# A change to a kernel

A Trainium2 kernel in Tile. Each change is traced through the code before it is run; then its result is given, and at the end why.

## The inputs

The reference program's inputs, by name, type and shape:

~~~text
L0_attn_x: float32 [4, 1024, 128]
L0_attn_in_proj_w: float32 [128, 288]
L0_attn_conv_w: float32 [4, 1, 288]
L0_attn_conv_b: float32 [288]
L0_attn_theta: float32 [1, 1, 32, 4, 4]
L0_attn_decay_slopes: float32 [28]
L0_attn_anchor_slopes: float32 [4]
L0_attn_score_scale: float32 [32]
L0_attn_deriv_logits: float32 [3]
L0_attn_norm_scale: float32 [32]
L0_attn_W_re: float32 [16, 4]
L0_attn_W_im: float32 [16, 4]
L0_attn_out_proj_w: float32 [128, 128]
L0_ffn_weight: float32 [128, 128]
L0_ffn_bias: float32 [128]
L1_attn_A_real: float32 [128]
L1_attn_A_imag: float32 [128]
L1_attn_B: float32 [128, 128]
L1_attn_C: float32 [128, 128]
L1_ffn_router_w: float32 [16, 128]
L1_ffn_bias: float32 [16]
L1_ffn_gate_w: float32 [16, 128, 128]
L1_ffn_up_w: float32 [16, 128, 128]
L1_ffn_down_w: float32 [16, 128, 128]
L1_ffn_sh_gate_w: float32 [128, 256]
L1_ffn_sh_up_w: float32 [128, 256]
L1_ffn_sh_down_w: float32 [256, 128]
L2_attn_WQ_w: float32 [128, 128]
L2_attn_WQ_b: float32 [128]
L2_attn_WK_w: float32 [128, 128]
L2_attn_WK_b: float32 [128]
L2_attn_WV_w: float32 [128, 128]
L2_attn_WV_b: float32 [128]
L2_attn_Wo_w: float32 [128, 128]
L2_attn_Wo_b: float32 [128]
L2_ffn_gate_w: float32 [8, 128]
L2_ffn_w_gate: float32 [512, 128]
L2_ffn_w_up: float32 [512, 128]
L2_ffn_w_down: float32 [128, 512]
L2_ffn_A1: float32 [8, 16, 128]
L2_ffn_B1: float32 [8, 512, 16]
L2_ffn_A3: float32 [8, 16, 128]
L2_ffn_B3: float32 [8, 512, 16]
L2_ffn_A2: float32 [8, 16, 512]
L2_ffn_B2: float32 [8, 128, 16]
L3_attn_key: float32 [256, 4, 128]
L3_attn_value: float32 [256, 4, 128]
L3_attn_u_w: float32 [256, 128]
L3_attn_u_b: float32 [256]
L3_attn_v_w: float32 [256, 128]
L3_attn_v_b: float32 [256]
L3_attn_o_w: float32 [128, 256]
L3_attn_o_b: float32 [128]
L3_attn_pos: float32 [8, 255]
L3_attn_zero: float32 [8, 1]
L3_attn_neg: float32 [8, 255]
L3_ffn_router_w: float32 [32, 128]
L3_ffn_router_bias: float32 [32]
L3_ffn_gate_w: float32 [32, 128, 128]
L3_ffn_up_w: float32 [32, 128, 128]
L3_ffn_down_w: float32 [32, 128, 128]
L3_ffn_sgate_w: float32 [512, 128]
L3_ffn_sup_w: float32 [512, 128]
L3_ffn_sdown_w: float32 [128, 512]
~~~

## The kernel

This version passes the check below. Parts that the changes do not touch are left out, as marked.

~~~python
import itertools
import math
from contextlib import ExitStack
import numpy as np
import concourse.bass as bass
import concourse.tile as tile
from concourse import mybir
from concourse._compat import with_exitstack
F32 = mybir.dt.float32
I32 = mybir.dt.int32
U32 = mybir.dt.uint32
AF = mybir.ActivationFunctionType
# ... lines 13 to 16 left out
P = 128
B, L, D = 4, 1024, 128
NT = B * L // P
TB = L // P
BLK = 512
# ... lines 22 to 25 left out
QT = NT // NQT
QC = QT * P
VW = 16
KH, HC, MF, CK = 32, 4, 4, 4
# ... lines 30 to 32 left out
E2, F2, R2, K2 = 8, 512, 16, 2
# ... lines 34 to 53 left out
class Kernel:
    def __init__(self, ctx, tc, ins, out, cols, consts, rows):
# ... lines 56 to 102 left out
        for lay, ne, k in (("l1", E1, K1), ("l2", E2, K2), ("l3", E3, K3)):
            for pt in {"l1": self.both, "l2": self.by_rows, "l3": self.parts}[lay]:
                tl = -(-((pt.nt * P * k + (P - 1) * ne) // P) // 4) * 4
# ... lines 106 to 112 left out
    def pool(self, ctx, name, bufs=1, right=False, **kw):
# ... lines 114 to 119 left out
    def tile(self, pool, shape, tag, dt=F32, bufs=None):
        kw = {} if bufs is None else {"bufs": bufs}
        return pool.tile(shape, dt, tag=tag, name=f"{tag}_{next(self.count)}", **kw)
# ... lines 123 to 126 left out
    def mm(self, out, lhsT, rhs, start=True, stop=True):
        return self.nc.tensor.matmul(out, lhsT, rhs, start=start, stop=stop)
    def transposes(self, ps, dst, srcs, on_act=True, tag="tp"):
        nc = self.nc
        pt = self.tile(ps, [P, BLK], tag)
        n = len(srcs)
        for k, s in enumerate(srcs):
            nc.tensor.transpose(pt[:, k * P : (k + 1) * P], s, self.ident)
        if on_act:
            nc.scalar.copy(dst, pt[:, : n * P])
        else:
            nc.vector.tensor_copy(dst, pt[:, : n * P])
# ... lines 139 to 176 left out
    def turned(self, ps, t0, on_act=True, tag="tp"):
# ... lines 178 to 184 left out
    def queued(self, side):
        n = len(self.traced)
        got = next(side, None)
        behind = mybir.DependencyInfo(mybir.DependencyClass.NoSync, mybir.DependencyReason.DATA)
        for i in self.traced[n:]:
            if i.engine in self.latest:
                self.tc.add_manual_dep(i, self.latest[i.engine], behind, reason="queued behind")
        return got
    def mix(self, main, side, pace=1.0, drain=True):
        engines = (mybir.EngineType.PE, mybir.EngineType.Activation, mybir.EngineType.DVE, mybir.EngineType.Pool)
        due = 0.0
        while True:
            n = len(self.traced)
            got = next(main, None)
# ... lines 199 to 206 left out
        while drain and (got := self.queued(side)):
            yield got
    def l0_setup(self, ctx):
# ... lines 210 to 258 left out
        ds = c1("ds")
# ... lines 260 to 264 left out
        self.turn = self.tile(wp, [P, MF], "turn")
# ... lines 266 to 306 left out
    def l0_attn(self, qs):
# ... lines 308 to 310 left out
        with ExitStack() as ctx:
            bp, tp, psy = self.l0_bp, self.l0_tp, self.l0_psy
# ... lines 313 to 409 left out
    def quantize(self, tp, dst, src, nblk, apart=False):
# ... lines 411 to 434 left out
    def l0_weight(self):
        with ExitStack() as ctx:
            tp = self.pool(ctx, "l0wq", 1, right=True)
# ... lines 438 to 441 left out
    def l0_ffn(self, qs, beside=False):
        nc, tc, x = self.nc, self.tc, self.x
        with ExitStack() as ctx:
            tp = self.pool(ctx, "l0ft", 4, right=True)
# ... lines 446 to 448 left out
            for q in qs:
# ... lines 450 to 463 left out
                for g in range(2):
# ... lines 465 to 467 left out
                    if not beside:
                        self.mm(po, self.ident, lb.to_broadcast([P, 4, D]), True, False)
                    for k in range(4):
                        self.mm(po[:, k, :], xdT[:, k * P : (k + 1) * P], self.l0_wT, beside, beside or k == 3)
# ... lines 472 to 474 left out
                self.norm(self.quarter(q), by="dve" if beside else "act", on_act=not beside)
                yield (6.0,)
                for g in range(2):
                    self.turned(ps, t0 + g * 4, tag=tag("tp"))
                yield (4.0,)
    def l1_setup(self):
# ... lines 481 to 516 left out
        while n < TQ:
            t = self.tile(self.small, [P, TQ // 2], "cm", bufs=2)[:, :n]
            u = self.tile(self.small, [P, TQ // 2], "cm", bufs=2)[:, :n]
# ... lines 520 to 546 left out
    def l1_attn(self, qs, beside=False):
# ... lines 548 to 552 left out
        with ExitStack() as ctx:
            tp = self.pool(ctx, "l1t", 2, right=True)
            ps = self.side if beside else self.pool(ctx, "l1ps", 2, space=PSUM)
            tag = lambda t: "s" if beside else "pu" if t == "pu" else "po"
            for q in qs:
                pu = []
                for h in range(2):
                    z = self.tile(ps, [P, BLK], tag("pu"))
                    self.mm(z, self.l1_b, xT[:, q * QC + h * BLK : q * QC + (h + 1) * BLK])
                    pu.append(z.rearrange("p (b t) -> p b t", b=B // 2))
                g = []
                for r in range(2):
                    b = self.tile(tp, [P, QC], "b")
# ... lines 566 to 570 left out
                    s = self.tile(tp, [P, QC], f"g{r}")
# ... lines 572 to 589 left out
                for h in range(2):
                    po = self.tile(ps, [P, 4, D], tag("po"))
                    for k in range(4):
                        c = slice((h * 4 + k) * P, (h * 4 + k + 1) * P)
                        for r in range(2):
                            self.mm(po[:, k, :], g[r][:, c], self.l1_c[:, r, :], r == 0, r == 1)
# ... lines 596 to 598 left out
                self.norm(self.quarter(q), by="dve" if beside else "act", on_act=not beside)
                yield (6.0,)
                for h in range(2):
                    self.turned(ps, q * QT + h * 4, tag=tag("tp"))
                yield (4.0,)
    def logits(self, pl, wr, t0, nt):
        for t in range(nt):
            self.mm(pl[:, t, :], self.xT[:, (t0 + t) * P : (t0 + t + 1) * P], wr)
    def topk_mask(self, pool, s, nt, ne, k):
        nc, pad = self.nc, 8 - k
        sv = self.tile(pool, [P, nt, ne + pad], "sv")
        nc.vector.memset(sv[:, :, ne:], LOW)
        nc.vector.tensor_copy(sv[:, :, :ne], s)
        m8 = self.tile(pool, [P, nt, 8], "m8")
        for t in range(nt):
            nc.vector.max(m8[:, t, :], sv[:, t, :ne])
# ... lines 615 to 617 left out
        mask = self.tile(pool, [P, nt, ne], "mask")
        nc.vector.tensor_scalar(mask, sv[:, :, :ne], MARK, None, ALU.is_equal)
        return mask
    def softmax(self, pool, lg, nt, ne):
        nc = self.nc
        red = self.tile(pool, [P, nt], "red")
        bc = lambda a: a.unsqueeze(2).to_broadcast([P, nt, ne])
# ... lines 625 to 630 left out
    def weigh(self, pool, w, nt, ne, add, least, scale):
# ... lines 632 to 638 left out
        nc.vector.tensor_tensor(w, w, red.unsqueeze(2).to_broadcast([P, nt, ne]), ALU.mult)
    def glu(self, ps, hp, dst, wg, wu, blk):
        nc = self.nc
        c = slice(blk * BLK, (blk + 1) * BLK)
        pg = self.tile(ps, [P, BLK], "pg")
        self.mm(pg, wg, self.xT[:, c])
        pu = self.tile(ps, [P, BLK], "pu")
        self.mm(pu, wu, self.xT[:, c])
        sg = self.tile(hp, [P, BLK], "sg")
        nc.scalar.activation(sg, pg, AF.Silu)
        nc.vector.tensor_tensor(dst, sg, pu, ALU.mult)
    def down(self, ps, h, wd, nch):
        py = self.tile(ps, [P, 4, D], "py")
        for k in range(4):
            for c in range(nch):
                self.mm(py[:, k, :], h[:, c, k * P : (k + 1) * P], wd[:, c, :], c == 0, c == nch - 1)
        return py
    def l1_route(self, part):
# ... lines 657 to 659 left out
        with ExitStack() as ctx:
# ... lines 661 to 669 left out
            EG = E1 // NG1
            sg = s.rearrange("p t (g e) -> p (t g) e", e=EG)
# ... lines 672 to 674 left out
            tt(hi1, sg[:, :, 0], sg[:, :, 1], ALU.max)
            tt(lo1, sg[:, :, 0], sg[:, :, 1], ALU.min)
            tt(hi2, sg[:, :, 2], sg[:, :, 3], ALU.max)
            tt(lo2, sg[:, :, 2], sg[:, :, 3], ALU.min)
# ... lines 679 to 697 left out
            tt(sg, sg, em, ALU.mult)
            ts(em, em, 1.0, None, ALU.subtract)
            tt(sg, sg, em, ALU.add)
# ... lines 701 to 708 left out
    def l1_shared(self, part, ws=None):
        nc, x = self.nc, self.x
        with ExitStack() as ctx:
            cp = self.pool(ctx, "l1sc" + part.name)
            hp = self.pool(ctx, "l1sh" + part.name, 2)
            ps = self.pool(ctx, "l1sp" + part.name, 2, space=PSUM)
            swg, swu, swd = ws or (self.load(cp, self.ins["l1_sw" + k]) for k in "gud")
            for blk in range(part.t0 // 4, (part.t0 + part.nt) // 4):
                h = self.tile(hp, [P, 2, BLK], "hs")
                for c in range(2):
                    f = slice(c * P, (c + 1) * P)
                    self.glu(ps, hp, h[:, c, :], swg[:, f], swu[:, f], blk)
                py = self.down(ps, h, swd, 2)
                tl = slice(blk * 4, blk * 4 + 4)
                nc.vector.tensor_tensor(x[:, tl, :], py, x[:, tl, :], ALU.add)
                yield (5.5,)
    def l1_close(self, part, yp):
        nc, x = self.nc, self.x
        for q in range(part.q0, part.q0 + part.nq):
            yield from self.collect("l1", part, K1, yp, (q - part.q0) * QT, QT)
            self.norm(self.quarter(q))
            tl = slice(q * QT, (q + 1) * QT)
            nc.sync.dma_start(out=self.xsave[:, tl, :], in_=x[:, tl, :])
# ... lines 732 to 735 left out
    def l2_setup(self):
        nc, col, cst = self.nc, self.col, self.cst
        with ExitStack() as c2:
# ... lines 739 to 751 left out
            self.mm(ps[:, : 2 * D], cst["all1"], flat(sq), True, False)
            self.mm(ps[:, : 2 * D], cst["all1"], flat(bb), False, True)
# ... lines 754 to 767 left out
    def l2_logits(self, ps, t4, lg0, tag):
        pl = self.tile(ps, [P, BLK], tag)[:, : 4 * E2].rearrange("p (t e) -> p t e", e=E2)
        for k in range(4):
            self.mm(pl[:, k, :], t4[:, k * P : (k + 1) * P], self.l2_wr)
        self.nc.vector.tensor_copy(self.l2_lg[:, lg0 : lg0 + 4, :], pl)
    def l2_attn(self, hf):
# ... lines 774 to 777 left out
        with ExitStack() as low, ExitStack() as ctx:
# ... lines 779 to 786 left out
            tp = self.pool(low, "l2t", 2)
# ... lines 788 to 800 left out
            def prepare(b):
# ... lines 802 to 805 left out
                def project(dst, i, j):
                    pq = self.tile(ps_m, [P, BLK], "s")
                    self.mm(pq.rearrange("p (q t) -> p q t", q=2), w[:, i + j, :], xTv[:, b, 2 * hf : 2 * hf + 2, :])
                    t = rot[j] = self.tile(tp, [P, BLK], "rot")
# ... lines 810 to 819 left out
                def values():
                    pv = self.tile(ps_m, [P, BLK], "s")
                    for k in range(4):
                        t = tile_of(b, 4 * hf + k)
                        self.mm(pv[:, k * P : (k + 1) * P], xT[:, t * P : (t + 1) * P], w[:, 4, :])
# ... lines 825 to 838 left out
            def finish(b, oc):
                o = self.tile(tp, [P, 4, NH, DK], "o")
# ... lines 841 to 843 left out
                def turn(t):
                    ot = self.tile(ps_m, [P, HG, 4, 32], "s")
                    for m in range(HG):
                        nc.tensor.transpose(
                            ot[:, m].rearrange("p r c -> p (r c)"), oc[m][:, t * P : (t + 1) * P], self.ident
                        )
                    den = self.tile(self.small, [P, HG, 4], "den")
                    nc.vector.reciprocal(den, ot[:, :, :, DK])
                    nc.vector.tensor_tensor(
                        o[:, t].rearrange("p (r m) d -> p m r d", m=HG),
                        ot[:, :, :, 0:DK],
                        den.unsqueeze(3).to_broadcast([P, HG, 4, DK]),
                        ALU.mult,
                    )
                def back():
                    oT = made["oT"] = self.tile(tp, [P, BLK], "oT")
# ... lines 860 to 862 left out
                def out():
                    pv = self.tile(ps_m, [P, 4, D], "s")
                    for t in range(4):
                        self.mm(pv[:, t, :], made["oT"][:, t * P : (t + 1) * P], w[:, 5, :])
                    nc.vector.tensor_tensor(mine, pv.rearrange("p (q k) d -> p q k d", k=2), mine, ALU.add)
                    self.norm(tiles, by="dve")
                def routed():
                    made["t4"] = self.tile(tp, [P, BLK], "t4")
# ... lines 871 to 874 left out
                return [lambda t=t: turn(t) for t in range(4)] + [back, out, lambda: None, routed, logits]
# ... lines 876 to 900 left out
            def scores(u):
# ... lines 902 to 904 left out
                for m, jh, jp, cu, cq in pieces(u):
                    for r in (2, 0, 1, 3):
                        k = slice(32 * r, 32 * r + 32)
                        tc.keep_in_program_order(
                            self.mm(sc[r // 2][:, r % 2, cu], keys[jh][b][k, jp * P : (jp + 1) * P], qm[k, m, cq])
                        )
                scs[u] = sc
            def weights(u):
                sc = scs.pop(u)
# ... lines 914 to 927 left out
            def values_of(u, prs):
                b, i = u
                for n, (m, jh, jp, cu, cq) in enumerate(pieces(u)):
# ... lines 931 to 933 left out
                    for r in (2, 0, 1, 3):
                        c0 = (4 * r + m) * VW
                        tc.keep_in_program_order(
                            self.mm(
# ... lines 938 to 941 left out
                for m in [m for m in pos if ends[m][-1] == i]:
                    t = self.tile(tp, [P, BLK], "oc", bufs=5)
                    oc.append(t)
                    nc.scalar.copy(t, pos.pop(m))
# ... lines 946 to 952 left out
            def slot():
                nonlocal due
                due = min(due + rate, 1.5)
                if due >= 1.0 and todo and len(pos) < 2:
                    due -= 1.0
                    todo.pop(0)()
            for n, u in enumerate(units):
# ... lines 960 to 964 left out
                if n + 1 < len(units):
                    nxt = units[n + 1]
                    while nxt[0] != b and todo:
                        while len(pos) > 1:
                            values_of(*late.pop(0))
                        todo.pop(0)()
                    scores(nxt)
                slot()
                if len(late) > 1:
                    values_of(*late.pop(0))
# ... lines 975 to 979 left out
            values_of(*late.pop(0))
# ... lines 981 to 987 left out
    def l2_attn_general(self):
        nc, tc, x, xT, col, cst = self.nc, self.tc, self.x, self.xT, self.col, self.cst
        nc.sync.dma_start(out=x, in_=self.xsave)
        with ExitStack() as ctx:
            cp = ctx.enter_context(tc.tile_pool(name="l2gc", bufs=1))
            bp = ctx.enter_context(tc.tile_pool(name="l2gb", bufs=1))
            pp = ctx.enter_context(tc.tile_pool(name="l2gp", bufs=3))
            ps_s = ctx.enter_context(tc.tile_pool(name="l2gs", bufs=1, space=PSUM))
            ps_t = ctx.enter_context(tc.tile_pool(name="l2gt", bufs=1, space=PSUM))
            ps_o = ctx.enter_context(tc.tile_pool(name="l2go", bufs=1, space=PSUM))
# ... lines 998 to 1002 left out
            for b in range(B):
                qT = self.tile(bp, [P, L], "qT")
                kT = self.tile(bp, [P, L], "kT")
                for dst, i in ((qT, 0), (kT, 2)):
                    for hf in range(2):
                        c = slice(hf * BLK, (hf + 1) * BLK)
                        part = []
                        for j in range(2):
                            pq = self.tile(ps_t, [P, BLK], "tp")
                            self.mm(
# ... lines 1013 to 1026 left out
                for i in range(TB):
                    t = tile_of(b, i)
                    pv = self.tile(ps_o, [P, D], "pv")
                    self.mm(pv, xT[:, t * P : (t + 1) * P], w[:, 4, :])
# ... lines 1031 to 1036 left out
                for i in range(TB):
                    n = (i + 1) * P
                    po = self.tile(ps_o, [P, NH, DK + 1], "po")
                    for hd in range(NH):
                        r = slice(32 * (hd // 4), 32 * (hd // 4) + 32)
                        sc = self.tile(ps_s, [P, L], "sc")
                        for c0 in range(0, n, BLK):
                            c = slice(c0, min(n, c0 + BLK))
                            self.mm(sc[:, c], qT[r, i * P : (i + 1) * P], km[r, hd % 4, c])
# ... lines 1046 to 1052 left out
                        for j0 in range(0, i + 1, 4):
                            nj = min(4, i + 1 - j0)
                            pT = self.tile(pp, [P, BLK], "pT")
                            self.transposes(
                                ps_t, pT[:, : nj * P],
                                [pr[:, (j0 + j) * P : (j0 + j + 1) * P] for j in range(nj)],
                                on_act=(hd % 2 == 0),
                            )
                            for j in range(nj):
                                self.mm(
# ... lines 1063 to 1074 left out
                    self.mm(pv, oT, w[:, 5, :])
# ... lines 1076 to 1078 left out
            for hf in range(2):
                for b in range(B):
# ... lines 1081 to 1083 left out
                    self.transposes(ps_t, t4, tiles, on_act=False)
                    self.l2_logits(ps_t, t4, (hf * B + b) * 4, "tp")
    def positions(self, cp, name, mask, w, nt, ne, k):
        nc, ps = self.nc, self.side
        tt, ts = nc.vector.tensor_tensor, nc.vector.tensor_scalar
        n = nt * ne
        mk = mask.rearrange("p t e -> p (t e)")
        pt = self.tile(ps, [P, BLK], "s")[:, :n]
        self.mm(pt, self.cst["all1"], mk)
        by_e = lambda a: a.rearrange("p (t e) -> p e t", e=ne)
        tot = self.tile(cp, [P, ne, nt], "ptot")
        nc.vector.tensor_copy(tot, by_e(pt))
        keep = self.tile(cp, [P, ne, nt], "pkeep")
# ... lines 1097 to 1099 left out
        inc = self.tile(cp, [P, ne, nt], "pinc")
        nc.vector.tensor_tensor_scan(flat(inc), flat(keep), flat(tot), 0.0, ALU.mult, ALU.add)
        tl = self.tile(cp, [P, ne], "ptl")
        ts(tl, inc[:, :, nt - 1], 1.0 / P, 63.5 / P, ALU.mult, ALU.add)
        ts(tl, tl, RND, None, ALU.add)
        ts(tl, tl, RND, None, ALU.subtract)
        end = self.tile(cp, [P, ne], "pend")
        nc.vector.tensor_tensor_scan(end, self.ones[:, :ne], tl, 0.0, ALU.mult, ALU.add)
        base = self.tile(cp, [P, ne], "pbase")
        tt(base, end, tl, ALU.subtract)
        ts(base, base, float(P), 1.0, ALU.mult, ALU.add)
        tt(inc, inc, tot, ALU.subtract)
        tt(inc, inc, base.unsqueeze(2).to_broadcast([P, ne, nt]), ALU.add)
        pr = self.tile(ps, [P, BLK], "s")[:, :n]
        self.mm(pr, self.cst["before"], mk)
        pm = self.tile(cp, [P, nt, ne], "ppm")
        tt(pm, pr.rearrange("p (t e) -> p t e", e=ne), inc.rearrange("p e t -> p t e"), ALU.add)
        tt(pm, pm, mask, ALU.mult)
        m8 = self.tile(cp, [P, nt, 8], "pm8")
        for t in range(nt):
            nc.vector.max(m8[:, t, :], pm[:, t, :])
# ... lines 1121 to 1123 left out
        cmpt = self.tile(cp, [P, ne], "pcmp")
# ... lines 1125 to 1127 left out
        ts(eid, eid, float(ne - 1), None, ALU.min)
        pe = self.tile(ps, [P, BLK], "s")
        nc.tensor.transpose(pe[0:1, :P], eid, self.ident)
        ids = self.tile(self.routes, [1, P], f"ids{name}", I32)
        nc.vector.tensor_copy(ids, pe[0:1, :P])
        used = self.tile(self.routes, [1, 1], f"used{name}", I32)
        nc.vector.tensor_copy(used, end[0:1, ne - 1 : ne])
        wk = self.tile(self.routes, [P, nt, k], f"wk{name}")
        for i in range(k):
            eq = self.tile(cp, [P, nt, ne], "peq")
            tt(eq, pm, m8[:, :, i : i + 1].to_broadcast([P, nt, ne]), ALU.is_equal)
            tt(eq, eq, w, ALU.mult)
            nc.vector.tensor_reduce(wk[:, :, i], eq, AX.X, ALU.add)
        self.route[name] = [pos, wk, ids, [], used]
    def indirect(self, apart=(), **kw):
# ... lines 1143 to 1149 left out
        for o in [o for o in self.moved if o not in mine][-2:]:
            self.tc.add_manual_dep(ins.ins, o, behind, reason="queued behind")
# ... lines 1152 to 1173 left out
    def spaced(self, gen, *spacing):
        while True:
            self.spacing = spacing
            got = next(gen, None)
            self.spacing = None
            if got is None:
                return
            yield got
    def spread(self, lay, part, k):
        pos, _, _, done, _ = self.route[lay + part.name]
        rows = self.lists[lay, part.name][0]
        for t in range(part.nt):
            for i in range(k):
                ins = self.indirect(
                    apart=done,
                    out=rows, out_offset=bass.IndirectOffsetOnAxis(ap=pos[:, t, i : i + 1], axis=0),
                    in_=self.x[:, part.order[t], :], in_offset=None,
                )
                done.append(ins)
            yield (self.step * k,)
        self.listed.add(lay + part.name)
    def gathered(self, pool, rows, g, done, want):
        nc = self.nc
        xg = self.tile(pool, [P, 4, D], "xg")
        ld = nc.sync.dma_start(out=xg, in_=rows[g * 4 * P : (g + 1) * 4 * P, :].rearrange("(t p) d -> p t d", p=P))
        assert len(done) == want
        for o in done:
            self.tc.add_manual_dep(
                ld.ins, o.ins.name,
                mybir.DependencyInfo(mybir.DependencyClass.Sync, mybir.DependencyReason.DATA),
                reason="rows of all tokens",
            )
        return xg
    def experts_of(self, ids, g, ne):
        _, es = self.nc.values_load_multi_w_load_instructions(
            ids[0:1, g * 4 : g * 4 + 4], engines=[mybir.EngineType.PE], min_val=0, max_val=ne - 1,
            skip_runtime_bounds_check_because="clamped to the last expert",
        )
        return es
    def likely(self, part, ne, k):
        return -(-(part.nt * k + ne // 2) // 4) * 4
    def rest_of(self, used, at, tl, body):
        if at >= tl:
            return
        n = self.nc.values_load(used, min_val=0, max_val=tl, skip_runtime_bounds_check_because="a list's tiles")
        with self.tc.If(n > at):
            for g in range(at // 4, tl // 4):
                body(g)
        self.traced = self.nc.cur_bb.bb.instructions
        self.latest.clear()
        self.moved.clear()
    def zero_lists(self, *lays):
        for (lay, name), (rows, ys, tl) in self.lists.items():
            if lay not in lays:
                continue
            part = next(p for p in (*self.parts, *self.by_rows, *self.both) if p.name == name)
            ne, k = {"l1": (E1, K1), "l2": (E2, K2), "l3": (E3, K3)}[lay]
            for t, at in ((rows, 0), (ys, self.likely(part, ne, k))):
                if at < tl:
                    self.nc.sync.dma_start(
                        out=t[at * P :, :].rearrange("(t p) d -> p t d", p=P),
                        in_=self.zero.unsqueeze(1).to_broadcast([P, tl - at, D]),
                    )
    def collect(self, lay, part, k, yp, first=0, nt=None, which=None):
        nc = self.nc
        pos, wk = self.route[lay + part.name][:2]
        assert f"made {lay}{part.name}" in self.listed
        ys = self.lists[lay, part.name][1]
        late = []
        def add():
            t, yt, _ = late.pop(0)
# ... lines 1245 to 1249 left out
        for t in which or range(first, first + (nt or part.nt)):
            yt = self.tile(yp, [P, k, D], "yt")
            for i in range(k):
                self.indirect(
                    out=yt[:, i, :], out_offset=None, in_=ys,
                    in_offset=bass.IndirectOffsetOnAxis(ap=pos[:, t, i : i + 1], axis=0),
                )
            late.append((t, yt, self.moved_by + 4.0))
            if len(late) == yp.bufs:
                while late[0][2] > self.now:
# ... lines 1260 to 1262 left out
        while late:
            while late[0][2] > self.now:
# ... lines 1265 to 1267 left out
    def l2_weights(self):
        nc = self.nc
        NC = F2 // P
        with ExitStack() as ctx:
# ... lines 1272 to 1278 left out
            for e in range(E2):
                for i in range(3):
                    am = self.tile(wp, [P, P], "am")
                    nc.scalar.activation(am, ab[:, i, :], AF.Copy, scale=em[:, e : e + 1])
                    pw = self.tile(self.side, [P, F2], "s")
                    self.mm(pw, self.ident, big[:, i, :], True, False)
                    if i < 2:
                        self.mm(pw, am, big[:, 3 + i, :], False, True)
                    else:
                        for c in range(NC):
                            f = slice(c * P, (c + 1) * P)
                            self.mm(pw[:, f], big[:, 5, f], am, False, c == NC - 1)
                    we = self.tile(wp, [P, F2], "we")
                    nc.scalar.copy(we, pw)
                    c0 = (e * 3 + i) * F2
                    nc.sync.dma_start(out=self.wall2[:, c0 : c0 + F2], in_=we)
# ... lines 1295 to 1308 left out
    def l2_wall(self, ctx, later=False):
        cp = self.pool(ctx, "l2fw")
        wall = self.tile(cp, [P, E2 * 3 * F2], "wall")
        def load():
            for e in range(E2):
                c = slice(e * 3 * F2, (e + 1) * 3 * F2)
                self.nc.sync.dma_start(out=wall[:, c], in_=self.wall2[:, c])
                yield (2.0,)
        if later:
            return wall, load()
        for _ in load():
            pass
        return wall
    def l2_experts(self, part, wall):
        nc = self.nc
        NC, EW = F2 // P, 3 * F2
        pos, wk, ids, done, used = self.route["l2" + part.name]
        rows, ys, total = self.lists["l2", part.name]
        tl = self.likely(part, E2, K2)
# ... lines 1328 to 1334 stand in the diff
                self.transposes(ps, xgT, [xg[:, i, :] for i in range(4)], on_act=True, tag="tp")
                groups[g] = [xgT, None, None]
            def up(n):
                g, i = divmod(n, 4)
                if i == 0:
                    groups[g][1] = self.experts_of(ids, g, E2)
# ... lines 1341 to 1364 stand in the diff
                    yg = self.tile(hp, [P, 4, D], "yg", bufs=2)
                    nc.vector.tensor_copy(yg, py)
                    nc.sync.dma_start(
                        out=ys[g * 4 * P : (g + 1) * 4 * P, :].rearrange("(t p) d -> p t d", p=P), in_=yg
                    )
                    groups.pop(g)
            def rest(g):
# ... lines 1372 to 1392 stand in the diff
    def l3_attn(self, part, exps=False):
        nc, tc, x, xT, col = self.nc, self.tc, self.x, self.xT, self.col
        stt = nc.vector.scalar_tensor_tensor
        NC = D13 // P
        with ExitStack() as ctx:
            cp = self.pool(ctx, "l3c" + part.name, right=True)
            vp = self.pool(ctx, "l3v" + part.name, right=True)
            ps = self.side
            wuv = self.load(cp, self.ins["l3_uv"])
            wo = self.load(cp, self.ins["l3_o"])
            def silu(dst, pz, i):
                if not exps:
                    nc.scalar.activation(dst, pz, AF.Silu, bias=col["l3_b"][:, i : i + 1])
                    return
                nc.scalar.activation(dst, pz, AF.Identity, bias=col["l3_b"][:, i : i + 1])
                th = self.tile(vp, [P, BLK], "th", bufs=2)
                nc.scalar.activation(th, dst, AF.Tanh, scale=0.5)
                stt(dst, th, 1.0, dst, ALU.add, ALU.mult)
            for q in range(part.q0, part.q0 + part.nq):
                mv, rstd = self.norm(self.quarter(q), by="dve" if exps else "act", on_act=True)
# ... lines 1413 to 1426 left out
                for g in range(2):
                    sg = slice(q * QT + g * 4, q * QT + g * 4 + 4)
                    sq = self.tile(vp, [P, 4, D], "sq")
                    r = rms[:, g * 4 : g * 4 + 4]
                    nc.vector.tensor_tensor(sq, x[:, sg, :], r.unsqueeze(2).to_broadcast([P, 4, D]), ALU.mult)
                    stt(
                        x[:, sg, :], x[:, sg, :], 2.0, self.row["l3_ob"].unsqueeze(1).to_broadcast([P, 4, D]),
# ... lines 1434 to 1440 left out
                u = self.tile(vp, [P, NC, B, TQ], "u")
                for c in range(NC):
                    v = self.tile(vp, [P, B, TQ], "v")
                    for i, dst in ((1, v), (0, u[:, c])):
                        for g in range(2):
                            pz = self.tile(ps, [P, BLK], "s")
                            self.mm(pz, wuv[:, i, c * P : (c + 1) * P], xq[:, g * BLK : (g + 1) * BLK])
                            silu(dst[:, 2 * g : 2 * g + 2, :].rearrange("p b t -> p (b t)"), pz, i * NC + c)
                            yield (2.3,)
                    cf = col["toep"][:, c * 7 : (c + 1) * 7]
                    for i in range(B):
                        y = self.tile(vp, [P, TQ], "y", bufs=1 if exps else 2)
# ... lines 1453 to 1464 left out
                for g in range(2):
                    py = self.tile(ps, [P, 4, D], "s")
                    for k in range(4):
                        b, h = (g * 4 + k) // 2, k % 2
                        for c in range(NC):
                            self.mm(py[:, k, :], u[:, c, b, h * P : (h + 1) * P], wo[:, c, :], c == 0, c == NC - 1)
                    sg = slice(q * QT + g * 4, q * QT + g * 4 + 4)
                    nc.vector.tensor_tensor(x[:, sg, :], py, x[:, sg, :], ALU.add)
                    yield (3.0,)
                self.norm(self.quarter(q), by="dve" if exps else "act", on_act=True)
# ... lines 1475 to 1498 left out
    def held(self, part, sh):
        s = slice(part.t0, part.t0 + part.nt)
        self.nc.vector.tensor_tensor(self.x[:, s, :], sh, self.x[:, s, :], ALU.add)
        yield (1.0,)
# ... lines 1503 to 1505 left out
    def l3_shared(self, part, sw, sh=None):
        nc, x = self.nc, self.x
        NC = FS3 // P
        with ExitStack() as c2:
            hp = self.pool(c2, "l3sh" + part.name, 2)
            ps = self.pool(c2, "l3sp" + part.name, 2, space=PSUM)
            assert sh is not None or "l3" + part.name in self.listed
            wd = sw[:, 2, :].rearrange("p (c d) -> p c d", d=D)
            for blk in range(part.t0 // 4, (part.t0 + part.nt) // 4):
                h = self.tile(hp, [P, NC, BLK], "hs", bufs=1)
                for c in range(NC):
                    f = slice(c * P, (c + 1) * P)
                    self.glu(ps, hp, h[:, c, :], sw[:, 0, f], sw[:, 1, f], blk)
                py = self.down(ps, h, wd, NC)
                if sh is None:
                    s = slice(blk * 4, blk * 4 + 4)
                    nc.vector.tensor_tensor(x[:, s, :], py, x[:, s, :], ALU.add)
                else:
                    t = blk * 4 - part.t0
                    nc.scalar.copy(sh[:, t : t + 4, :], py)
                yield (9.0,)
    def l3_wall(self, ctx, right=False):
        cp = self.pool(ctx, "l3fw", right=right)
        return self.load(cp, self.ins["l3_sw"]), self.load(cp, self.ins["l3_w"])
    def l1_wall(self, ctx):
        cp = self.pool(ctx, "l1fw")
        return self.load(cp, self.ins["l1_w"])
    def small_experts(self, lay, ne, part, wall, held=None):
        nc = self.nc
        pos, wk, ids, done, used = self.route[lay + part.name]
        rows, ys, total = self.lists[lay, part.name]
        tl = self.likely(part, ne, K3)
        with ExitStack() as ctx:
# ... lines 1539 to 1545 stand in the diff
                self.transposes(ps, xgTs[g], [xg[:, i, :] for i in range(4)], on_act=True, tag="tp")
            def up(g):
                es = ess[g] = self.experts_of(ids, g, ne)
                xgT = xgTs.pop(g)
                h = hs[g] = self.tile(gp, [P, 4, P], "hg")
# ... lines 1551 to 1573 stand in the diff
                    marks = (pm,)
                else:
                    marks = (pm, nc.vector.tensor_copy(yg, py))
                nc.sync.dma_start(
                    out=ys[g * 4 * P : (g + 1) * 4 * P, :].rearrange("(t p) d -> p t d", p=P), in_=yg
                )
                return marks
# ... lines 1581 to 1600 stand in the diff
                    self.listed.add(f"made {lay}{part.name}")
                yield (3.7, *marks)
    def l1_experts(self, part, wall):
        return self.small_experts("l1", E1, part, wall)
    def l3_experts(self, part, wall, held=None):
        return self.small_experts("l3", E3, part, wall, held)
    def finish(self, part):
        for q in range(part.q0, part.q0 + part.nq):
            self.norm(self.quarter(q))
            yield (5.0,)
            for b in range(B):
                t = tile_of(b, 2 * q)
                self.nc.sync.dma_start(
                    out=self.out[b, q * TQ : (q + 1) * TQ, :].rearrange("(k p) d -> p k d", p=P),
                    in_=self.x[:, t : t + 2, :],
                )
            yield (1.0,)
    def chain(self, *gens):
        for g in gens:
            yield from g
    def when(self, ready):
        while not ready():
# ... lines 1623 to 1626 left out
    def served(self, gen, *others):
        others = list(others)
        while True:
            while others and others[0][0]():
                yield from others.pop(0)[1]
            got = next(gen, None)
            if got is None and not others:
                return
            yield got or (1.0,)
    def abreast(self, *gens):
        now = [[0.0, g] for g in gens]
        at = 0.0
        while now:
            first = min(now, key=lambda c: c[0])
            got = next(first[1], None)
            if got is None:
                now.remove(first)
                continue
            first[0] += got[0]
            least = min(c[0] for c in now)
            yield (least - at, *got[1:])
# ... lines 1648 to 1652 left out
    def onward(self, part, exps=False):
# ... lines 1654 to 1657 left out
    def press(self, side, ready):
        while not ready():
            self.now += self.queued(side)[0]
# ... lines 1661 to 1675 left out
    def all(self):
# ... lines 1677 to 1680 left out
        with ExitStack() as ctx:
            lgp = self.pool(ctx, "l2lg")
            self.l2_lg = self.tile(lgp, [P, NT, E2], "lg")
            with ExitStack() as early:
# ... lines 1685 to 1696 left out
                with ExitStack() as c2:
                    wall = self.l1_wall(c2)
                    yp = self.pool(c2, "l1ya", 5, right=True)
                    side = self.chain(self.l2_norms(), self.l0_ffn((2, 3), True), self.l1_attn((2, 3), True))
                    self.run(self.mix(self.chain(self.l1_shared(a, self.l1_sw), self.l1_experts(a, wall)), side, 2.0, False))
                    self.run(self.mix(self.abreast(self.l2_weights(), side), self.l1_close(a, yp)))
            with ExitStack() as c2:
                wall = self.l1_wall(c2)
# ... lines 1705 to 1707 left out
                self.run(self.mix(self.chain(self.l1_experts(r, wall), self.l1_shared(r)), self.chain(loads, self.spaced(self.routed(a2), 1, 2, 1.45))))
# ... lines 1709 to 1716 left out
            with ExitStack() as c3:
                with ExitStack() as c2:
                    wall = self.l2_wall(c2)
                    self.press(on, listed("l2m"))
                    self.run(self.mix(self.l2_experts(m2, wall), on, drain=False))
# ... lines 1722 to 1724 left out
                    self.run(self.mix(self.l2_experts(n2, wall), on, drain=False))
# ... lines 1726 to 1746 left out
                for p in (b, c):
# ... lines 1748 to 1752 left out
                    ahead = self.chain(self.held(p, sh), on) if p is c else self.held(p, sh)
                    self.run(self.mix(self.l3_experts(p, wall3, ahead), on, 0.75, False))
                self.run(self.close(c, yp))
        bad = self.nc.values_load(self.flag[0:1, 0:1], min_val=0, max_val=1)
        with self.tc.If(bad > 0):
            with ExitStack() as ctx:
# ... lines 1759 to 1767 left out
                for p in self.parts:
                    self.run(self.onward(p))
                    with ExitStack() as c2:
                        sw, wall = self.l3_wall(c2)
                        self.run(self.l3_shared(p, sw), self.l3_experts(p, wall))
# ... lines 1773 to 1819 left out
def _arrange(inp):
# ... lines 1821 to 1870 left out
    a["l1_w"] = np.stack([g[f"L1_ffn_{nm}_w"].transpose(1, 0, 2) for nm in ("gate", "up", "down")], axis=2).reshape(P, -1)
    a["l3_w"] = np.stack([g[f"L3_ffn_{nm}_w"].transpose(2, 0, 1) for nm in ("gate", "up", "down")], axis=2).reshape(P, -1)
# ... lines 1873 to 1878 left out
    a["l2_big"] = np.stack(
        [
# ... lines 1881 to 1883 left out
            g["L2_ffn_B1"].transpose(0, 2, 1).reshape(er, F2),
            g["L2_ffn_B3"].transpose(0, 2, 1).reshape(er, F2),
            g["L2_ffn_A2"].reshape(er, F2),
# ... lines 1887 to 1917 left out
~~~

## The check

Each version is built for the chip and then run in the instruction-level simulator with its race detector on. The run must end, and the outputs must be finite and agree with the reference within bounds. A version can fail by a data race, a semaphore race, a deadlock, NaN or inf, wrong values, a read of memory that it has not written, or a refusal by the build. The simulator fills memory that was never written with NaN and refuses most reads of bytes that still belong to an earlier tile. Tile gives a tile its slot at its first write; tiles of one tag take their slots in the order in which the code first writes them, while other ready work may be reordered; a deadlock over slots is found when the kernel is built.

## Change 1, to the kernel above

~~~diff
--- before.py
+++ after.py
@@ -1328,7 +1328,7 @@
         with ExitStack() as ctx:
             hp = self.pool(ctx, "l2fh" + part.name, 2)
             ps = self.pool(ctx, "l2fps" + part.name, 1, space=PSUM)
-            groups, gus, hTs = {}, {}, {}
+            groups, hs = {}, {}
             def inputs(g):
                 xg = self.gathered(hp, rows, g, done, part.nt * K2)
                 xgT = self.tile(hp, [P, BLK], "xgT")
@@ -1341,24 +1341,24 @@
                 xgT, es, _ = groups[g]
                 gu = self.tile(ps, [P, 2, F2], "gu", bufs=2)
                 for j in range(2):
-                    self.mm(gu[:, j, :], xgT[:, i * P : (i + 1) * P], wall[:, bass.ds(es[i] * EW + j * F2, F2)])
+                    for c in range(NC):
+                        self.mm(
+                            gu[:, j, c * P : (c + 1) * P],
+                            wall[:, bass.ds(es[i] * EW + j * F2 + c * P, P)], xgT[:, i * P : (i + 1) * P],
+                        )
                 sg = self.tile(hp, [P, F2], "sg", bufs=2)
                 nc.scalar.activation(sg, gu[:, 0, :], AF.Silu)
-                h = gus[n] = self.tile(hp, [P, F2], "hg", bufs=4)
+                h = hs[n] = self.tile(hp, [P, F2], "hg", bufs=4)
                 nc.vector.tensor_tensor(h, sg, gu[:, 1, :], ALU.mult)
-            def turn(n):
-                h = gus.pop(n)
-                hT = hTs[n] = self.tile(hp, [P, F2], "hT", bufs=3)
-                self.transposes(ps, hT, [h[:, c * P : (c + 1) * P] for c in range(NC)], on_act=n % 2 == 0, tag="tp")
             def down(n):
                 g, i = divmod(n, 4)
                 if i == 0:
                     groups[g][2] = self.tile(ps, [P, 4, D], "yp")
                 _, es, py = groups[g]
-                hT = hTs.pop(n)
+                h = hs.pop(n)
                 for c in range(NC):
                     self.mm(
-                        py[:, i, :], hT[:, c * P : (c + 1) * P],
+                        py[:, i, :], h[:, c * P : (c + 1) * P],
                         wall[:, bass.ds(es[i] * EW + 2 * F2 + c * P, P)], c == 0, c == NC - 1,
                     )
                 if i == 3:
@@ -1372,21 +1372,17 @@
                 inputs(g)
                 for n in range(g * 4, g * 4 + 4):
                     up(n)
-                    turn(n)
                     down(n)
             inputs(0)
             up(0)
             up(1)
-            for n in range(tl + 1):
+            for n in range(tl):
                 if n + 2 < tl:
                     up(n + 2)
-                if n < tl:
-                    turn(n)
                 if n % 4 == 0 and n + 4 < tl:
                     inputs(n // 4 + 1)
-                if n:
-                    down(n - 1)
-                if n == tl:
+                down(n)
+                if n + 1 == tl:
                     self.rest_of(used, tl, total, rest)
                     self.listed.add("made l2" + part.name)
                 yield (3.3,)
@@ -1539,7 +1535,7 @@
             gp = self.pool(ctx, lay + "fg" + part.name, 3)
             ps = self.pool(ctx, lay + "fpe" + part.name, 2, space=PSUM)
             ng = tl // 4
-            xgTs, ess, hs, hTs = {}, {}, {}, {}
+            xgTs, ess, hs = {}, {}, {}
             def inputs(g):
                 xg = self.gathered(gp, rows, g, done, part.nt * K3)
                 xgTs[g] = self.tile(gp, [P, BLK], "xgT")
@@ -1551,23 +1547,19 @@
                 for c in range(2):
                     pg = self.tile(ps, [P, 2, 2, P], "gu")
                     for i in range(2):
-                        self.mm(
-                            pg[:, i].rearrange("p a f -> p (a f)"),
-                            xgT[:, (2 * c + i) * P : (2 * c + i + 1) * P],
-                            wall[:, bass.ds(es[2 * c + i] * (3 * P), 2 * P)],
-                        )
+                        for j in range(2):
+                            self.mm(
+                                pg[:, j, i, :], wall[:, bass.ds(es[2 * c + i] * (3 * P) + j * P, P)],
+                                xgT[:, (2 * c + i) * P : (2 * c + i + 1) * P],
+                            )
                     sg = self.tile(gp, [P, 2, P], "sg")
-                    nc.scalar.activation(sg, pg[:, :, 0, :], AF.Silu)
-                    nc.vector.tensor_tensor(h[:, 2 * c : 2 * c + 2, :], sg, pg[:, :, 1, :], ALU.mult)
-            def turn(g):
-                h = hs.pop(g)
-                hT = hTs[g] = self.tile(gp, [P, BLK], "hT")
-                self.transposes(ps, hT, [h[:, i, :] for i in range(4)], on_act=False, tag="tp")
+                    nc.scalar.activation(sg, pg[:, 0], AF.Silu)
+                    nc.vector.tensor_tensor(h[:, 2 * c : 2 * c + 2, :], sg, pg[:, 1], ALU.mult)
             def down(g):
-                es, hT = ess.pop(g), hTs.pop(g)
+                es, h = ess.pop(g), hs.pop(g)
                 py = self.tile(ps, [P, 4, D], "yp")
                 for i in range(4):
-                    pm = self.mm(py[:, i, :], hT[:, i * P : (i + 1) * P], wall[:, bass.ds(es[i] * (3 * P) + 2 * P, P)])
+                    pm = self.mm(py[:, i, :], h[:, i, :], wall[:, bass.ds(es[i] * (3 * P) + 2 * P, P)])
                 yg = self.tile(gp, [P, 4, D], "yg")
                 if lay == "l3" or g % 2:
                     nc.scalar.copy(yg, py)
@@ -1581,20 +1573,17 @@
             def rest(g):
                 inputs(g)
                 up(g)
-                turn(g)
                 down(g)
             inputs(0)
             inputs(1)
             up(0)
-            for g in range(ng + 1):
+            for g in range(ng):
                 if g + 1 < ng:
                     up(g + 1)
-                if g < ng:
-                    turn(g)
                 if g + 2 < ng:
                     inputs(g + 2)
-                marks = down(g - 1) if g else ()
-                if g == ng:
+                marks = down(g)
+                if g + 1 == ng:
                     while held and (got := self.queued(held)):
                         self.now += got[0]
                     self.rest_of(used, tl, total, rest)
~~~

### Trace

1. The hunks in order.
- `l2_experts` dicts: `gus`, `hTs` become `hs`.
- `up(n)`: each `gu[:, j, :]` matmul becomes NC = 4 matmuls with a `wall` chunk as lhsT and `xgT` as rhs. `turn` and tag `hT` go. `down` reads `h`.
- `rest(g)` and the loop: `tl` trips instead of `tl + 1`, with `down(n)` in trip n.
- `small_experts`: `hTs` goes. `pg` is indexed `[:, j, i, :]` with swapped operands. `sg` and `h` read `pg[:, 0]` and `pg[:, 1]`. `turn` goes and `down` reads `h[:, i, :]`.
- Its `rest` and loop: `ng` trips, and `marks = down(g)` every trip.

2. Is the L2 product right? The Trainium skill (TensorE page) gives `lhsT.T @ rhs`. The old form was xgT [D, tok] with wall [D, 512], giving [tok, 512], which `turn` then transposed chunk by chunk into [f, tok]. The new form is a wall chunk [D, 128 f] with xgT [D, 128 tok], giving [128 f, 128 tok] at columns c*128..c*128+127. The offset `es[i] * EW + j * F2 + c * P` for j=1, c=3 is 512+384 = 896, and it ends at 1024, before the down weights at `2 * F2`. Old `hT[:, c * P ...]` held exactly this block. SiLU and the product are elementwise, so `h` equals old `hT`.

3. Does the new `down` read it properly? lhsT is h[:, c*P..] as [f, tok] and rhs is the down chunk [f, D], accumulated over c = 0..3 with start at 0 and stop at 3. The result is [tok, D] in `py[:, i, :]`, as before.

4. Could the start flags of four matmuls in one bank lose data? `gu` is 2*512*4 = 4096 bytes, two banks, with j choosing the bank. Each `self.mm` defaults to start=True. The Trainium skill (PSUM page) says such a matmul clears the written bits of the bank but keeps its data. No chunk is added to later: c=1 clears the bits of c=0, whose values stay. The accumulation groups live in `yp`, another tile, and run one after another. Each group covers its own 128 columns, so finished columns stay too.

5. Small experts, c = 0. `pg` [P, 2, 2, P] is 2048 bytes, one bank. The writes are (j,i) = (0,0),(1,0),(0,1),(1,1), covering all 512 columns before either reader. `pg[:, 0]` is [P, 2, P]: the gates of the two token tiles. `pg[:, 1]` holds the ups. Both match `sg` [P, 2, P] and `h[:, 0:2, :]`. For c = 1, tiles 2 and 3 use `es[2]`, `es[3]` and land in `h[:, 2:4, :]`. Tile i therefore keeps its own expert in `down`. `_arrange` stacks gate, up, down on axis 2, so offset `j * P` takes gate at 0 and up at 128, and down remains at 256.

6. Can ScalarE and VectorE collide in the `pg` bank? VectorE reads `sg`, which ScalarE writes from that bank, so the data dependency puts the VectorE read after the activation. The next writer of the slot waits for its release by both readers. The swap adds no engine access beside these.

7. L2 loop by hand, with tl = 8 as example. Prologue: inputs(0), up(0), up(1).
- n=0: up(2), inputs(1), down(0).
- n=1: up(3), down(1).
- n=2: up(4), which finds `groups[1]` and loads its registers, then down(2).
- n=3: up(5), down(3), which stores and pops group 0.
- n=4: up(6); inputs(2) is skipped because 8 < 8 is false; down(4).
- n=7: down(7) stores group 1, then `n + 1 == tl` runs `rest_of` once.
`likely` rounds to a multiple of 4, so the last `down` always has i == 3 and stores before the list is called made.

8. Could a slot wait close a cycle? `hg` has 4 slots, and at most h(n), h(n+1), h(n+2) are live. `gu` has 2 slots: up(2) waits for the readers of gu(0), traced earlier, which need no later instruction. `xgT` has 2: inputs(2) needs group 0's last reader, up(3), traced at n=1 before inputs(2) at n=4. `yp` has one: down(4) waits for the copy made in down(3). `tp` keeps `inputs` as sole user. In `rest`, up and down alternate, which holds less. Nothing waits forward.

9. Small loop, ng = 3: inputs(0), inputs(1), up(0). g=0: up(1), inputs(2), down(0). g=1: up(2), down(1). g=2: down(2), held, `rest_of`. `hg` has 3 slots with two live, and `xgT` has 3 with two waiting at most. `ess` and `hs` are popped once each. `yg` is written fully before its store.

10. Does the extra non-empty `marks` at g=0 upset ordering? It holds the last matmul and the copy of `down(0)`, both already traced. `queued` adds edges from later side instructions to earlier ones, which agrees with trace order. Lines 199 to 206 of `mix` are left out. The last yield after `rest_of` carried marks of the last `down` before too.

11. One trip fewer advances the side work less. `collect` asserts a "made" name, added in the last trip. `gathered` asserts `len(done) == want`; `self.press(on, listed("l2m"))` guards m2, and the lines before n2 are left out. The early mix without drain is followed by one that drains by default, over the same `side`.

12. Legality: the stationary chunk is 128 by 128 fp32 in SBUF and moving N is 128, within limits. Offsets are whole fp32 elements. What is new is a register-held start for lhsT; the PE registers already exist through `experts_of`. The Trainium skill does not say that the stationary operand may not be register-addressed. A larger count of register expressions is the residue of risk. Space shrinks, since `hT` goes and no tag is added.

13. Are removed names still used? `turn`, `gus` and `hTs` vanish from both loops and both `rest` bodies. `NC` remains defined. The PE read of `h` now waits on VectorE's product through the tile dependency, replacing the transpose and its copy.

14. Weighing: the layout, flags, slots and last trips all close. The riskiest new access is the register-addressed `wall[:, bass.ds(es[i] * EW + j * F2 + c * P, P)]` as lhsT. It stays inside the loaded tile by `max_val=ne - 1` and is placed on PE by `engines=[mybir.EngineType.PE]`. The forecast is that the version passes, with a small remainder for a build refusal or a pacing assertion in left-out lines.

Verdict before the run: it passes the check (chance of passing: 83 in 100).

### Result

The version was refused by the build.

~~~text
AssertionError: a register-held lhsT / LDWEIGHTS address is not supported with float32 operands
  line 1609, in chain: yield from g
  line 1579, in small_experts: up(0)
  line 1551, in up: self.mm(
  line 128, in mm: return self.nc.tensor.matmul(out, lhsT, rhs, start=start, stop=stop)
~~~

## Trying a fix

The build refuses a register-held lhsT address with float32 operands. In `small_experts`, `up(0)` passes `wall[:, bass.ds(es[2 * c + i] * (3 * P) + j * P, P)]` as lhsT, and `es` comes from registers. Before the change `wall` was the moving operand in all these matmuls; swapping the operands set the refusal off. Step 12 noticed the new form but took it as allowed. `l2_experts` has the same slip in `up`, with `es[i] * EW + j * F2 + c * P`. Both `down` bodies keep `wall` as rhs and are sound. A repair that keeps the swap and float32 has to give lhsT a fixed address while the product stays transposed. Copying the chosen gate and up columns to a fixed tile does that, and VectorE then needs the expert registers too.

~~~diff
--- before.py
+++ after.py
@@ -1207,5 +1207,5 @@
     def experts_of(self, ids, g, ne):
         _, es = self.nc.values_load_multi_w_load_instructions(
-            ids[0:1, g * 4 : g * 4 + 4], engines=[mybir.EngineType.PE], min_val=0, max_val=ne - 1,
+            ids[0:1, g * 4 : g * 4 + 4], engines=[mybir.EngineType.PE, mybir.EngineType.DVE], min_val=0, max_val=ne - 1,
             skip_runtime_bounds_check_because="clamped to the last expert",
         )
@@ -1342,8 +1342,10 @@
                 gu = self.tile(ps, [P, 2, F2], "gu", bufs=2)
                 for j in range(2):
+                    wt = self.tile(hp, [P, F2], "wt", bufs=3)
+                    nc.vector.tensor_copy(wt, wall[:, bass.ds(es[i] * EW + j * F2, F2)])
                     for c in range(NC):
                         self.mm(
                             gu[:, j, c * P : (c + 1) * P],
-                            wall[:, bass.ds(es[i] * EW + j * F2 + c * P, P)], xgT[:, i * P : (i + 1) * P],
+                            wt[:, c * P : (c + 1) * P], xgT[:, i * P : (i + 1) * P],
                         )
                 sg = self.tile(hp, [P, F2], "sg", bufs=2)
@@ -1547,8 +1549,10 @@
                 for c in range(2):
                     pg = self.tile(ps, [P, 2, 2, P], "gu")
+                    wt = self.tile(gp, [P, 2, 2 * P], "wt")
                     for i in range(2):
+                        nc.vector.tensor_copy(wt[:, i, :], wall[:, bass.ds(es[2 * c + i] * (3 * P), 2 * P)])
                         for j in range(2):
                             self.mm(
-                                pg[:, j, i, :], wall[:, bass.ds(es[2 * c + i] * (3 * P) + j * P, P)],
+                                pg[:, j, i, :], wt[:, i, j * P : (j + 1) * P],
                                 xgT[:, (2 * c + i) * P : (2 * c + i + 1) * P],
                             )
~~~

Every lhsT now has a fixed address, and the registers serve VectorE reads and the moving operand of `down`. Tag `wt` takes three slots of 2048 bytes in each pool, exactly what `hT` held, so the space total stays. Each slot waits only for matmuls traced earlier. The fp32 copy keeps the values. The remaining risks are VectorE's register count, the two-engine register load and left-out pacing lines; they weigh less than the evidence for a pass. Chance of passing: 80 in 100.

The patched version passed the check.

The run confirms that copying the gate and up columns to `wt` cures the fault for the check; the patched version was not run on a chip. `wt` and the swap in `l2_experts` were tested only together with the small experts. The h transposes stay gone. The price is two VectorE copies per L2 tile and four per small group, which the swapped matmuls must await, and registers on a second engine.

## Why change 1 failed

The rule comes from the build's message: with float32 operands, lhsT may not start at an address held in a register, whatever the bounds of that address. Before the change the expert matmuls kept to it because the register-held slice of `wall` was rhs, while the stationary operand, such as `xgT`, started at an offset known at build time. The algebra of the swap was right; the operand's role was the fault.

On a chip. The build refuses this version, so no program exists and nothing reaches a chip.

The trace in hindsight. Step 12 went wrong. It singled out the right operand, then took the new form as allowed without support and counted only a "residue of risk". Step 14 repeated this, answering legality with the bound `max_val=ne - 1` and the choice of engine, neither of which concerns the operand's role.

The printed code gave a warning: the register-held `bass.ds` slices in the expert matmuls before the change were all rhs, and `dt=F32` is the default in `tile`. That was a reason to lower the forecast, though it did not prove the rule.

Step 10 has a smaller slip: for `lay == "l3"` the printed branch gives `marks = (pm,)`, the matmul alone and not the copy too. Step 11 has another: in the later `mix` the old `side` stands inside `abreast` in the first argument, so it is part of `main`, and the default drain finishes `self.l1_close(a, yp)` instead. Neither bore on the refusal.

The algebra of steps 2, 3 and 5 holds, and the patched version keeps that layout.

To carry over. When a change gives a matmul a new lhsT, as a swap of operands does, check whether that lhsT is a float32 slice with a register-held start: this builder refuses it, even where the offset is in bounds and the product is algebraically right.
